# A change to a kernel

A Trainium2 kernel in Tile for eight cores. Each change is traced through the code before it is run; then its result is given, and at the end why.

## The inputs

From the reference program:

~~~python
kernel_name = 'mk_flamingo_gated_d2_seqx_r8_74a391'
~~~

The reference program's inputs, by name, type and shape, before any split over the cores:

~~~text
x: bfloat16 [8, 128, 128]
ctx_1024: bfloat16 [8, 120, 128]
g_xattn: bfloat16 [2]
g_ffn: bfloat16 [2]
L0_xattn_ln_gamma: bfloat16 [128]
L0_xattn_ln_beta: bfloat16 [128]
L0_xattn_w_q: bfloat16 [128, 1024]
L0_xattn_w_kv: bfloat16 [128, 2048]
L0_xattn_w_out: bfloat16 [1024, 128]
L0_xattn_b_out: bfloat16 [128]
L0_xattn_gate: bfloat16 [1]
L0_ffn_gate_w: bfloat16 [128, 8]
L0_ffn_gate_b: bfloat16 [8]
L0_ffn_w1: bfloat16 [8, 128, 256]
L0_ffn_b1: bfloat16 [8, 256]
L0_ffn_w2: bfloat16 [8, 256, 128]
L0_ffn_b2: bfloat16 [8, 128]
L1_xattn_Wq: bfloat16 [128, 128]
L1_xattn_bq: bfloat16 [128]
L1_xattn_Wk: bfloat16 [128, 128]
L1_xattn_bk: bfloat16 [128]
L1_xattn_Wv: bfloat16 [128, 128]
L1_xattn_bv: bfloat16 [128]
L1_ffn_Wr1: bfloat16 [128, 32]
L1_ffn_br1: bfloat16 [32]
L1_ffn_Wr2: bfloat16 [32, 8]
L1_ffn_br2: bfloat16 [8]
L1_ffn_Ws1: bfloat16 [128, 512]
L1_ffn_bs1: bfloat16 [512]
L1_ffn_Ws2: bfloat16 [512, 128]
L1_ffn_bs2: bfloat16 [128]
L1_ffn_We1: bfloat16 [8, 128, 512]
L1_ffn_be1: bfloat16 [8, 512]
L1_ffn_We2: bfloat16 [8, 512, 128]
L1_ffn_be2: bfloat16 [8, 128]
~~~

## The kernel

This version passes the check below.

~~~python
import concourse.bass as bass
from concourse import mybir
from concourse.libnrt import (
    PhysicalAddress,
    get_dma_mask_from_physical,
    logical_to_physical_core_id,
)
from concourse.masks import make_identity
ALL8 = ("core_a", "core_b", "hbm")
BF = mybir.dt.bfloat16
F32 = mybir.dt.float32
ACT = mybir.ActivationFunctionType
ALU = mybir.AluOpType
AX = mybir.AxisListType
EPS = 1e-5
def input_shard_spec():
    return {"x": (ALL8, None, None), "ctx_1024": (ALL8, None, None)}
def gather_and_store(tc, out, mine, landing):
    nc = tc.nc
    with tc.collective(replica_groups=[list(range(8))], shared_outs=[landing[:]], sems=1) as cc:
        (recv,) = cc.sems
        for arm in tc.SwitchCoreId([mybir.EngineType.Pool]):
            rank = arm.logical % 8
            base = arm.logical - rank
            phys = [logical_to_physical_core_id(base + r, arm.node_id_4, trn_type="TRN2") for r in range(8)]
            root = phys[0]
            if rank == 0:
                total = 2 * sum(bin(get_dma_mask_from_physical(p, root)).count("1") for p in phys[1:])
                cc.wait_entry_barrier(synchronizes=[landing[:]])
                cc.wait_inc(recv, total, acquire=[landing[:]])
            else:
                pa = PhysicalAddress.from_phys(root, node_id=arm.node_id_4)
                for h in range(2):
                    cc.remote_dma(
                        landing[:, rank - 1, h * 128:(h + 1) * 128], mine[h * 64:(h + 1) * 64, :],
                        remote_sem=recv, pid=pa.pnc, routing_id=pa.rid,
                        dma_engine_mask=get_dma_mask_from_physical(arm.pa.phys, root),
                    )
        for h, eng in enumerate((nc.sync, nc.scalar)):
            eng.dma_start(out=out[0, :, :].rearrange("(i h) c -> h i c", h=2)[h], in_=mine[h * 64:(h + 1) * 64, :])
        nc.sync.dma_start(out=out[1:8, :, :].rearrange("r (i h) c -> i r (h c)", h=2), in_=landing[:])
def kernel(tc, ins, outs):
    nc = tc.nc
    with (
        tc.tile_pool(name="w", bufs=1) as W,
        tc.tile_pool(name="ps", bufs=1, space=bass.MemoryType.PSUM) as PS,
    ):
        E = mybir.EngineType
        with tc.manual_schedule(engines={E.PE, E.Activation, E.DVE, E.Pool, E.SP}):
            mine, landing = layers(tc, ins, W, PS)
        gather_and_store(tc, outs[0], mine, landing)
def layers(tc, ins, W, PS):
    nc = tc.nc
    V, S, PE, G = nc.vector, nc.scalar, nc.tensor, nc.gpsimd
    def w(shape, name, dt=BF):
        return W.tile(shape, dt, name=name, tag=name)
    def bank(i, name, shape=(128, 512), dt=F32):
        return PS.tile(list(shape), dt, name=name, tag=f"b{i}")
    col = lambda ap: ap.rearrange("(p o) -> p o", o=1)
    row = lambda ap: ap.rearrange("(o n) -> o n", o=1)
    xin = w([128, 128], "xin")
    x0 = w([128, 128], "x0", F32)
    order = w([128, 128], "order")
    ctx = w([120, 128], "ctx")
    wq = w([128, 1024], "wq")
    wkv = w([128, 2048], "wkv")
    wo = w([128, 8, 128], "wo")
    gw = w([128, 8], "gw")
    w1 = w([128, 8, 256], "w1")
    w2 = w([128, 8, 2, 128], "w2")
    aq = w([128, 128], "aq")
    ak = w([128, 128], "ak")
    av = w([128, 128], "av")
    wr1 = w([128, 128], "wr1")
    wr2 = w([128, 8], "wr2")
    ws1 = w([128, 512], "ws1")
    ws2 = w([128, 4, 128], "ws2")
    we1 = w([128, 8, 512], "we1")
    we2 = w([128, 8, 4, 128], "we2")
    cols = w([128, 4], "cols")
    br1 = w([128, 1], "br1")
    b1 = w([128, 256], "b1")
    be1 = w([128, 512], "be1")
    rows = w([1, 8 + 8 + 8 + 128 * 2], "rows")
    b2 = w([128, 128], "b2")
    be2 = w([128, 128], "be2")
    zero = w([128, 256], "zero")
    ones = w([128, 128], "ones")
    ident = w([128, 128], "ident")
    eps128 = w([128, 1], "eps128", F32)
    epst2 = w([128, 1], "epst2", F32)
    landing = w([64, 7, 256], "landing")
    vaug = w([120, 16, 65], "vaug")
    wfB = w([128, 128], "wfB")
    v1 = w([120, 129], "v1")
    nc.sync.dma_start(out=xin[:], in_=ins["x"][0])
    nc.scalar.dma_start(out=ctx[:], in_=ins["ctx_1024"][0])
    nc.gpsimd.dma_start(out=cols[:, 0:1], in_=col(ins["L0_xattn_ln_gamma"][:]))
    nc.gpsimd.dma_start(out=cols[:, 1:2], in_=col(ins["L0_xattn_ln_beta"][:]))
    V.memset(zero[:], 0.0)
    V.memset(ones[:], 1.0)
    V.memset(eps128[:], EPS * 128 * 128)
    V.memset(epst2[:], EPS * EPS)
    V.memset(vaug[:, :, 64:65], 1.0)
    V.memset(v1[:, 128:129], 1.0)
    V.memset(wr1[:], 0.0)
    V.memset(wr2[:], 0.0)
    V.memset(br1[:], 0.0)
    V.memset(br1[32:33, :], 1.0)
    V.memset(wfB[:], 0.0)
    wkv_in, wq_in = ins["L0_xattn_w_kv"], ins["L0_xattn_w_q"]
    nc.sync.dma_start(out=wkv[:, 0:512], in_=wkv_in[:, 0:512])
    nc.scalar.dma_start(out=wq[:, 0:512], in_=wq_in[:, 0:512])
    nc.sync.dma_start(out=wkv[:, 512:1024], in_=wkv_in[:, 512:1024])
    nc.sync.dma_start(out=wq[:, 512:1024], in_=wq_in[:, 512:1024])
    nc.sync.dma_start(out=wkv[:, 1024:2048], in_=wkv_in[:, 1024:2048])
    S.preload_act_table_set("natural_log_exp_and_others")
    make_identity(nc, ident[:])
    G.tensor_copy(order[:].rearrange("t (h i) -> t h i", h=2), ident[:].rearrange("t (i h) -> t h i", h=2))
    nc.gpsimd.dma_start(out=rows[:, 0:2], in_=row(ins["g_xattn"][:]))
    nc.gpsimd.dma_start(out=rows[:, 2:4], in_=row(ins["g_ffn"][:]))
    nc.gpsimd.dma_start(out=rows[:, 4:5], in_=row(ins["L0_xattn_gate"][:]))
    nc.gpsimd.dma_start(out=rows[:, 24:152], in_=row(ins["L0_xattn_b_out"][:]))
    G.memset(b1[:], 0.0)
    G.memset(b2[:], 0.0)
    nc.gpsimd.dma_start(out=b1[0:8, :], in_=ins["L0_ffn_b1"][:])
    nc.gpsimd.dma_start(out=gw[:], in_=ins["L0_ffn_gate_w"][:])
    nc.gpsimd.dma_start(out=rows[:, 8:16], in_=row(ins["L0_ffn_gate_b"][:]))
    nc.gpsimd.dma_start(out=cols[:, 3:4], in_=col(ins["L1_xattn_bk"][:]))
    nc.gpsimd.dma_start(out=b2[0:8, :], in_=ins["L0_ffn_b2"][:])
    nc.gpsimd.dma_start(out=cols[:, 2:3], in_=col(ins["L1_xattn_bq"][:]))
    nc.gpsimd.dma_start(out=rows[:, 152:280], in_=row(ins["L1_xattn_bv"][:]))
    G.memset(be1[:], 0.0)
    G.memset(be2[:], 0.0)
    nc.gpsimd.dma_start(out=be1[0:8, :], in_=ins["L1_ffn_be1"][:])
    nc.gpsimd.dma_start(out=be1[8:9, :], in_=row(ins["L1_ffn_bs1"][:]))
    nc.gpsimd.dma_start(out=wr1[:, 0:32], in_=ins["L1_ffn_Wr1"][:])
    nc.gpsimd.dma_start(out=wr2[0:32, :], in_=ins["L1_ffn_Wr2"][:])
    nc.gpsimd.dma_start(out=br1[0:32, :], in_=col(ins["L1_ffn_br1"][:]))
    nc.gpsimd.dma_start(out=wr2[32:33, :], in_=row(ins["L1_ffn_br2"][:]))
    nc.gpsimd.dma_start(out=be2[0:8, :], in_=ins["L1_ffn_be2"][:])
    nc.gpsimd.dma_start(out=be2[8:9, :], in_=row(ins["L1_ffn_bs2"][:]))
    G.memset(ws1[0:1, 0:1], 0.0)
    G.memset(landing[:], 0.0)
    nc.sync.dma_start(out=wo[:], in_=ins["L0_xattn_w_out"].rearrange("(t p) c -> p t c", p=128))
    nc.sync.dma_start(out=ak[:], in_=ins["L1_xattn_Wk"][:])
    nc.sync.dma_start(out=aq[:], in_=ins["L1_xattn_Wq"][:])
    nc.sync.dma_start(out=w1[:], in_=ins["L0_ffn_w1"].rearrange("e c h -> c e h"))
    nc.sync.dma_start(out=w2[:], in_=ins["L0_ffn_w2"].rearrange("e (p j) c -> p e (j c)", j=2))
    nc.sync.dma_start(out=av[:], in_=ins["L1_xattn_Wv"][:])
    nc.sync.dma_start(out=ws1[:], in_=ins["L1_ffn_Ws1"][:])
    nc.sync.dma_start(out=we1[:], in_=ins["L1_ffn_We1"].rearrange("e c h -> c e h"))
    nc.sync.dma_start(out=ws2[:], in_=ins["L1_ffn_Ws2"].rearrange("(p j) c -> p (j c)", j=4))
    nc.sync.dma_start(out=we2[:], in_=ins["L1_ffn_We2"].rearrange("e (p j) c -> p e (j c)", j=4))
    one1 = ones[0:1, :]
    dm = bank(7, "dm")
    def idle(n, cols_=256, t=dm):
        for _ in range(n):
            PE.matmul(t[:, 0:cols_], zero[:, 0:128], zero[:, 0:cols_], start=True, stop=True)
    def ln_stats(x, name):
        st = w([128, 6], name + "_st", F32)
        V.bn_stats(st[:], x)
        mv = w([128, 2], name + "_mv", F32)
        V.bn_aggr(mv[:], st[:])
        return mv
    def ln_apply(x, mv, rs, name, cols_=None):
        xn = w([128, 128], name + "_xn")
        V.tensor_scalar(xn[:], x, mv[:, 0:1], rs[:], ALU.subtract, ALU.mult)
        tp = bank(0, name + "_tp", (128, 128), BF)
        PE.transpose(tp[:], xn[:], (cols_ or ident)[:])
        return tp
    def ln_center(x, tot, name, b):
        sq = w([128, 128], name + "_sq")
        ss = w([128, 1], name + "_ss", F32)
        S.activation(sq[:], x[:], ACT.Square, accum_out=ss[:])
        nd = w([128, 1], name + "_nd", F32)
        V.scalar_tensor_tensor(nd[:], tot[:], tot[:], eps128[:], ALU.mult, ALU.subtract, reverse1=True)
        xc = w([128, 128], name + "_xc")
        V.tensor_scalar(xc[:], x[:], 128.0, tot[:], ALU.mult, ALU.subtract)
        tp = bank(b, name + "_tp", (128, 128), BF)
        PE.transpose(tp[:], xc[:], ident[:])
        xcT = w([128, 128], name + "_xcT")
        V.tensor_copy(xcT[:], tp[:])
        return xcT, ss, nd
    def ln_scale(xcT, ss, nd, name, b):
        lv = w([128, 1], name + "_lv", F32)
        S.activation(lv[:], ss[:], ACT.Ln, scale=128.0, bias=nd[:])
        rs = w([128, 1], name + "_rs")
        S.activation(rs[:], lv[:], ACT.Exp, scale=-0.5)
        R = bank(b, name + "_R", (128, 128))
        PE.matmul(R[:], rs[:].to_broadcast([128, 128]), ident[:], start=True, stop=True)
        xT = w([128, 128], name + "_xT")
        V.tensor_tensor(xT[:], xcT[:], R[:], ALU.mult)
        return xT
    idle(11)
    mv = ln_stats(xin[:], "ln0")
    ctp = bank(6, "ctp", (128, 120), BF)
    PE.transpose(ctp[:], ctx[:], ident[0:120, 0:120])
    ctxT = w([128, 120], "ctxT")
    V.tensor_copy(ctxT[:], ctp[:])
    lv = w([128, 1], "lv0", F32)
    S.activation(lv[:], mv[:, 1:2], ACT.Ln, scale=1.0 + EPS, bias=epst2[:])
    rs = w([128, 1], "rs0", F32)
    S.activation(rs[:], lv[:], ACT.Exp, scale=-0.5)
    xp = bank(5, "xp", (128, 128))
    PE.matmul(xp[:], order[:], xin[:], start=True, stop=True)
    sum0 = w([128, 1], "sum0", F32)
    S.activation(x0[:], xp[:], ACT.Copy, accum_out=sum0[:])
    idle(2)
    kT = w([128, 8, 120], "kT")
    qT = w([128, 8, 128], "qT")
    kps = [bank(1, "kp0"), bank(2, "kp1")]
    def k_mm(t):
        for j in range(4):
            p = 4 * t + j
            PE.matmul(kps[t][:, j * 120:(j + 1) * 120], wkv[:, p * 128:(p + 1) * 128], ctxT[:], start=True, stop=True)
    def k_copy(t):
        S.copy(kT[:, 4 * t:4 * t + 4, :], kps[t][:, 0:480].rearrange("p (j k) -> p j k", k=120))
    k_mm(0)
    tp = ln_apply(xin[:], mv, rs, "ln0", order)
    k_copy(0)
    k_mm(1)
    xT = w([128, 128], "xT0")
    V.tensor_scalar(xT[:], tp[:], cols[:, 0:1], cols[:, 1:2], ALU.mult, ALU.add)
    qps = []
    for i in range(4):
        qp = bank(3 + i, f"qp{i}")
        qps.append(qp)
        for j in range(2):
            p = 2 * i + j
            PE.matmul(qp[:, j * 128:(j + 1) * 128], wq[:, p * 128:(p + 1) * 128], xT[:], start=True, stop=True)
    def q_copy(i, copy):
        copy(qT[:, 2 * i:2 * i + 2, :], qps[i][:, 0:256].rearrange("p (j k) -> p j k", k=128))
    k_copy(1)
    q_copy(0, V.tensor_copy)
    q_copy(1, S.copy)
    q_copy(2, V.tensor_copy)
    nmean0 = w([128, 1], "nmean0", F32)
    V.tensor_scalar(nmean0[:], sum0[:], -1.0 / 128, None, ALU.mult)
    q_copy(3, S.copy)
    sps = {}
    nmax = w([128, 4, 4], "nmax")
    pT = w([120, 4, 512], "pT")
    half = [slice(0, 64), slice(64, 128)]
    def s_mm(t, b):
        for par in range(2):
            sps[2 * t + par] = bank(b[par], f"sp{2 * t + par}")
        for j in range(4):
            for par in range(2):
                r = half[par]
                PE.matmul(sps[2 * t + par][:, j * 120:(j + 1) * 120], qT[r, 4 * t + j, :], kT[r, 4 * t + j, :], start=True, stop=True)
    def s_max(g):
        V.tensor_reduce(nmax[:, g, :], sps[g][:, 0:480].rearrange("p (j k) -> p j k", k=120), AX.X, ALU.max, negate=True)
    vps = {}
    def v_mm(t, b):
        vps[t] = bank(b, f"vp{t}")
        PE.matmul(vps[t][0:120, :], ctxT[:], wkv[:, 1024 + 512 * t:1536 + 512 * t], start=True, stop=True)
    def v_copy(t):
        S.copy(vaug[:, 8 * t:8 * t + 8, 0:64], vps[t][0:120, :].rearrange("p (h d) -> p h d", d=64))
    sts = {}
    def st_mm(t, b):
        for par in range(2):
            sts[2 * t + par] = bank(b[par], f"st{2 * t + par}")
        for j in range(4):
            for par in range(2):
                r = half[par]
                PE.matmul(sts[2 * t + par][0:120, j * 128:(j + 1) * 128], kT[r, 4 * t + j, :], qT[r, 4 * t + j, :],
                          start=(j == 0), stop=False, skip_group_check=True)
    def inject(g, parts=1):
        for j in range(4):
            PE.matmul(sts[g][0:120, j * 128:(j + 1) * 128], nmax[:, g, j:j + 1].to_broadcast([128, 120]), ident[:],
                      start=False, stop=(j == 3), skip_group_check=True)
        n = 512 // parts
        for i in range(parts):
            S.activation(pT[:, g, i * n:(i + 1) * n], sts[g][0:120, i * n:(i + 1) * n], ACT.Exp, scale=0.125)
    ops = {}
    rds = {}
    oT = w([128, 8, 128], "oT")
    def e_of(p, par):
        g, j = 2 * (p // 4) + par, p % 4
        return pT[:, g, j * 128:(j + 1) * 128]
    oN = w([128, 8, 2, 64], "oN")
    heads = [[(p, 0) for p in range(4)], [(p, 1) for p in range(4)], [(4, 0), (4, 1), (5, 0), (5, 1)],
             [(6, 0), (6, 1), (7, 0), (7, 1)]]
    oNs = [oN[:, 0:4, 0, :], oN[:, 0:4, 1, :], oN[:, 4:6, :, :].rearrange("p a b d -> p (a b) d"),
           oN[:, 6:8, :, :].rearrange("p a b d -> p (a b) d")]
    def av_mm(g, b):
        ops[g] = bank(b, f"op{g}")
        for j, (p, par) in enumerate(heads[g]):
            PE.matmul(ops[g][:, j * 65:(j + 1) * 65], e_of(p, par), vaug[:, 2 * p + par, :], start=True, stop=True)
    def o_rec(g):
        rds[g] = w([128, 4], f"rd{g}", F32)
        V.reciprocal(rds[g][:], ops[g][:, 0:260].rearrange("p (j d) -> p j d", d=65)[:, :, 64])
    def o_mul(g):
        V.tensor_tensor(oNs[g], ops[g][:, 0:260].rearrange("p (j d) -> p j d", d=65)[:, :, 0:64],
                        rds[g][:].rearrange("p (j o) -> p j o", o=1).to_broadcast([128, 4, 64]), ALU.mult)
    def o_tr(p0, n, b, copy):
        otp = bank(b, f"otp{p0}", (128, n * 128), BF)
        for j in range(n):
            PE.transpose(otp[:, j * 128:(j + 1) * 128], oN[:, p0 + j, :, :].rearrange("p a d -> p (a d)"), ident[:])
        copy(oT[:, p0:p0 + n, :].rearrange("p a k -> p (a k)"), otp[:])
    def z_mm(p):
        PE.matmul(zp[:, 0:128], oT[:, p, :], wo[:, p, :], start=False, stop=(p == 7))
    v_mm(0, 7)
    v_copy(0)
    s_mm(0, (1, 0))
    s_max(0)
    v_mm(1, 3)
    v_copy(1)
    s_mm(1, (5, 2))
    s_max(1)
    st_mm(0, (6, 7))
    inject(0)
    s_max(2)
    inject(1)
    s_max(3)
    st_mm(1, (1, 0))
    inject(2)
    av_mm(0, 4)
    o_rec(0)
    o_mul(0)
    inject(3, 2)
    av_mm(1, 3)
    o_rec(1)
    o_mul(1)
    dmB = bank(6, "dmB")
    idle(2, 256, dmB)
    zp = bank(7, "zp")
    PE.matmul(zp[:, 128:133], one1, rows[:, 0:5], start=True, stop=True)
    ge = w([128, 5], "ge", F32)
    av_mm(2, 5)
    o_rec(2)
    S.activation(ge[:], zp[:, 128:133], ACT.Exp, scale=2.0)
    x0c = w([128, 128], "x0c", F32)
    S.activation(x0c[:], x0[:], ACT.Identity, bias=nmean0[:])
    av_mm(3, 2)
    o_mul(2)
    o_rec(3)
    V.tensor_scalar(ge[:], ge[:], 1.0, None, ALU.add)
    o_tr(0, 4, 1, S.copy)
    o_mul(3)
    PE.matmul(zp[:, 0:128], one1, rows[:, 24:152], start=True, stop=False)
    o_tr(4, 2, 0, S.copy)
    gr = w([128, 5], "gr", F32)
    V.reciprocal(gr[:], ge[:])
    idle(2, 256, dmB)
    o_tr(6, 1, 4, S.copy)
    o_tr(7, 1, 3, V.tensor_copy)
    for p in range(8):
        z_mm(p)
    gt = w([128, 5], "gt", F32)
    V.tensor_scalar(gt[:], gr[:], -2.0, 1.0, ALU.mult, ALU.add)
    g0 = w([128, 1], "g0", F32)
    V.tensor_tensor(g0[:], gt[:, 0:1], gt[:, 4:5], ALU.mult)
    hg = w([128, 1], "hg", F32)
    V.tensor_scalar(hg[:], gt[:, 3:4], 0.5, None, ALU.mult)
    x1 = w([128, 128], "x1", F32)
    sum1 = w([128, 1], "sum1", F32)
    V.scalar_tensor_tensor(x1[:], zp[:, 0:128], g0[:], x0c[:], ALU.mult, ALU.add, accum_out=sum1[:])
    c1 = bank(3, "c1")
    PE.matmul(c1[:, 0:120], ak[:], ctxT[:], start=True, stop=True)
    PE.matmul(c1[:, 128:256], aq[:], ident[:], start=True, stop=True)
    w1v = w1[:].rearrange("c e (p j) -> c e j p", j=2)
    b1v = b1[:].rearrange("e (p j) -> e j p", j=2)
    def pick(e):
        return ident[:, e:e + 1].to_broadcast([128, 128])
    hps = [bank((1, 2, 4, 5)[b], f"hp{b}") for b in range(4)]
    for b in range(4):
        for i in range(4):
            e, j = 2 * b + i // 2, i % 2
            PE.matmul(hps[b][:, i * 128:(i + 1) * 128], b1v[:, j, :], pick(e), start=(i == 0), stop=False, skip_group_check=True)
    cen1 = ln_center(x1, sum1, "ln1", 0)
    y0 = {}
    def f0_yb(t, es_):
        for i, e in enumerate(es_):
            y0[e] = t[:, i * 128:(i + 1) * 128]
            PE.matmul(y0[e], pick(e), b2[:], start=(i == 0), stop=False, skip_group_check=True)
    f0_yb(bank(7, "y01"), (0, 1))
    xT1 = ln_scale(*cen1, "ln1", 6)
    k1T = w([128, 120], "k1T")
    S.activation(k1T[:], c1[:, 0:120], ACT.Identity, bias=cols[:, 3:4])
    aqT = w([128, 128], "aqT")
    S.copy(aqT[:], c1[:, 128:256])
    lg = bank(0, "lg")
    PE.matmul(lg[:, 0:8], one1, rows[:, 8:16], start=True, stop=False)
    f0_yb(bank(3, "y23"), (2, 3))
    PE.matmul(lg[:, 0:8], xT1[:], gw[:], start=False, stop=True)
    h0 = w([128, 4, 512], "h0")
    nm = w([128, 1], "nm", F32)
    V.tensor_reduce(nm[:], lg[:, 0:8], AX.X, ALU.max, negate=True)
    m8 = w([128, 8], "m8", F32)
    V.max(m8[:], lg[:, 0:8])
    ee = w([128, 8], "ee", F32)
    es = w([128, 1], "es", F32)
    we = w([128, 8], "we", F32)
    def f0_main(b):
        for i in range(4):
            e, j = 2 * b + i // 2, i % 2
            PE.matmul(hps[b][:, i * 128:(i + 1) * 128], w1v[:, e, j, :], xT1[:], start=False, stop=(i == 3), skip_group_check=True)
    def f0_y(e):
        for j in range(2):
            k = 2 * (e % 2) + j
            PE.matmul(y0[e], h0[:, e // 2, k * 128:(k + 1) * 128], w2[:, e, j, :], start=False, stop=(j == 1), skip_group_check=True)
    def f0_step(acc, e):
        nxt = w([128, 128], f"acc{e}", F32)
        V.scalar_tensor_tensor(nxt[:], y0[e], we[:, e:e + 1], acc[:], ALU.mult, ALU.add)
        return nxt
    for b in range(4):
        f0_main(b)
    V.tensor_scalar(h0[:, 0, :], hps[0][:], 0.0, None, ALU.max)
    S.activation(ee[:], lg[:, 0:8], ACT.Exp, bias=nm[:], accum_out=es[:])
    S.activation(h0[:, 1, :], hps[1][:], ACT.Relu)
    rr = w([128, 1], "rr", F32)
    V.reciprocal(rr[:], es[:])
    V.scalar_tensor_tensor(we[:], lg[:, 0:8], m8[:, 1:2], ee[:], ALU.is_ge, ALU.mult)
    V.tensor_scalar(h0[:, 3, 256:512], hps[3][:, 256:512], 0.0, None, ALU.max)
    V.tensor_scalar(we[:], we[:], rr[:], gt[:, 2:3], ALU.mult, ALU.mult)
    S.activation(h0[:, 2, :], hps[2][:], ACT.Relu)
    S.activation(h0[:, 3, 0:256], hps[3][:, 0:256], ACT.Relu)
    ysc = w([128, 5, 128], "ysc")
    summed = {1: 0, 3: 1, 4: 2, 5: 3, 6: 4}
    def f0_dve(e):
        V.tensor_scalar(ysc[:, summed[e], :], y0[e], we[:, e:e + 1], None, ALU.mult)
    def f0_act(e):
        S.mul(ysc[:, summed[e], :], y0[e], we[:, e:e + 1])
    f0_yb(bank(6, "y45"), (4, 5))
    f0_y(0)
    f0_y(1)
    f0_y(2)
    f0_y(3)
    accA = f0_step(x1, 0)
    f0_dve(1)
    f0_act(3)
    accA = f0_step(accA, 2)
    f0_yb(bank(1, "y67"), (6, 7))
    f0_y(4)
    f0_y(5)
    f0_act(4)
    f0_act(5)
    f0_y(6)
    f0_y(7)
    f0_dve(6)
    accA = f0_step(accA, 7)
    c2 = bank(4, "c2")
    PE.matmul(c2[:, 0:120], aqT[:], k1T[:], start=True, stop=True)
    PE.matmul(c2[0:1, 128:248], cols[:, 2:3], k1T[:], start=True, stop=True)
    PE.matmul(c2[0:120, 256:384], ones[0:1, 0:120], rows[:, 152:280], start=True, stop=False)
    PE.matmul(c2[0:120, 256:384], ctxT[:], av[:], start=False, stop=True)
    zs = bank(2, "zs")
    for i in range(5):
        PE.matmul(zs[:, 0:128], ident[:], ysc[:, i, :], start=(i == 0), stop=(i == 4))
    x2 = w([128, 128], "x2", F32)
    sum2 = w([128, 1], "sum2", F32)
    V.scalar_tensor_tensor(x2[:], zs[:, 0:128], 1.0, accA[:], ALU.mult, ALU.add, accum_out=sum2[:])
    we1v = we1[:].rearrange("c e (p j) -> c e j p", j=4)
    ws1v = ws1[:].rearrange("c (p j) -> c j p", j=4)
    be1v = be1[:].rearrange("e (p j) -> e j p", j=4)
    hqs = {}
    def f1_bias(e, b):
        hqs[e] = bank(b, f"hq{e}")
        for j in range(4):
            PE.matmul(hqs[e][:, j * 128:(j + 1) * 128], be1v[:, j, :], pick(e), start=(j == 0), stop=False, skip_group_check=True)
    ws2g = w([128, 4, 128], "ws2g")
    G.tensor_scalar(ws2g[:], ws2[:], gt[:, 3:4], None, ALU.mult)
    s1 = bank(6, "s1")
    s1t = bank(0, "s1t")
    f1_bias(8, 5)
    cen2 = ln_center(x2, sum2, "ln2", 0)
    f1_bias(0, 1)
    xT2 = ln_scale(*cen2, "ln2", 7)
    gk = w([128, 120], "gk")
    S.copy(gk[:], c2[:, 0:120])
    bk = w([1, 120], "bk")
    S.copy(bk[:], c2[0:1, 128:248])
    S.mul(v1[:, 0:128], c2[0:120, 256:384], gt[0:120, 1:2])
    PE.matmul(s1[:, 0:120], one1, bk[:], start=True, stop=False)
    PE.matmul(s1t[0:120, 0:128], bk[:], one1, start=True, stop=False)
    PE.matmul(s1[:, 0:120], xT2[:], gk[:], start=False, stop=True)
    PE.matmul(s1t[0:120, 0:128], gk[:], xT2[:], start=False, stop=False)
    f1_bias(2, 2)
    f1_bias(3, 7)
    nm1 = w([128, 1], "nm1")
    V.tensor_reduce(nm1[:], s1[:, 0:120], AX.X, ALU.max, negate=True)
    PE.matmul(s1t[0:120, 0:128], nm1[:].to_broadcast([128, 120]), ident[:], start=False, stop=True)
    p1 = w([120, 128], "p1")
    S.activation(p1[:], s1t[0:120, 0:128], ACT.Exp, scale=float(128 ** -0.5))
    f1_bias(4, 6)
    o1 = bank(3, "o1")
    PE.matmul(o1[:, 0:129], p1[:], v1[:], start=True, stop=True)
    rd1 = w([128, 1], "rd1", F32)
    V.reciprocal(rd1[:], o1[:, 128:129])
    x3 = w([128, 128], "x3", F32)
    sum3 = w([128, 1], "sum3", F32)
    V.scalar_tensor_tensor(x3[:], o1[:, 0:128], rd1[:], x2[:], ALU.mult, ALU.add, accum_out=sum3[:])
    f1_bias(1, 4)
    idle(4, 256, bank(0, "dm3"))
    xT3 = ln_scale(*ln_center(x3, sum3, "ln3", 3), "ln3", 0)
    f1_bias(5, 3)
    h1 = w([128, 9, 512], "h1")
    def f1_main(e):
        for j in range(4):
            lw = we1v[:, e, j, :] if e < 8 else ws1v[:, j, :]
            PE.matmul(hqs[e][:, j * 128:(j + 1) * 128], lw, xT3[:], start=False, stop=(j == 3), skip_group_check=True)
    def silu(e):
        S.activation(h1[:, e, :], hqs[e][:], ACT.Silu)
    yq = {}
    def f1_y(e, t, i, start):
        yq[e] = t[:, i * 128:(i + 1) * 128]
        for j in range(4):
            rw = we2[:, e, j, :] if e < 8 else ws2g[:, j, :]
            PE.matmul(yq[e], h1[:, e, j * 128:(j + 1) * 128], rw, start=(start and j == 0), stop=(j == 3), skip_group_check=True)
    V.tensor_copy(wfB[:, 8:9], gt[:, 3:4])
    r1 = bank(0, "r1")
    PE.matmul(r1[:, 0:128], wr1[:], xT3[:], start=True, stop=True)
    f1_main(8)
    silu(8)
    r1s = w([128, 128], "r1s")
    V.tensor_scalar(r1s[:], r1[:, 0:128], br1[:], 0.0, ALU.add, ALU.max)
    f1_main(0)
    silu(0)
    l1 = bank(0, "l1")
    PE.matmul(l1[:, 0:8], r1s[:], wr2[:], start=True, stop=True)
    lr = l1[:, 0:8]
    n8 = w([128, 8], "n8", F32)
    V.max(n8[:], lr)
    d8 = w([128, 8], "d8", F32)
    V.tensor_scalar(d8[:], n8[:], n8[:, 0:1], None, ALU.subtract)
    f1_main(1)
    t8 = w([128, 8], "t8", F32)
    S.activation(t8[:], d8[:], ACT.Tanh, scale=0.5)
    silu(1)
    f1_main(2)
    silu(2)
    mh = w([128, 8], "mh", F32)
    V.tensor_scalar(mh[:], lr, n8[:, 1:2], hg[:], ALU.is_ge, ALU.mult)
    sg = w([128, 8], "sg", F32)
    V.tensor_scalar(sg[:], lr, n8[:, 0:1], 2.0, ALU.is_ge, ALU.mult)
    dn8 = w([128, 8], "dn8", F32)
    V.tensor_scalar(dn8[:], t8[:], -1.0, 1.0, ALU.mult, ALU.add)
    ms = w([128, 8], "ms", F32)
    V.scalar_tensor_tensor(ms[:], sg[:], -1.0, mh[:], ALU.add, ALU.mult)
    rd8 = w([128, 8], "rd8", F32)
    V.reciprocal(rd8[:], dn8[:])
    e8 = w([128, 8], "e8", F32)
    s8 = w([128, 1], "s8", F32)
    V.scalar_tensor_tensor(e8[:], t8[:], 1.0, rd8[:], ALU.add, ALU.mult, accum_out=s8[:])
    ed = w([128, 1], "ed", F32)
    V.tensor_scalar(ed[:], e8[:, 0:1], e8[:, 1:2], 0.25, ALU.subtract, ALU.mult)
    rs8 = w([128, 1], "rs8", F32)
    V.reciprocal(rs8[:], s8[:])
    f1_main(3)
    ya = bank(5, "ya")
    f1_y(8, ya, 0, True)
    f1_main(4)
    th = w([128, 1], "th", F32)
    S.activation(th[:], ed[:], ACT.Tanh, scale=rs8[:])
    silu(3)
    silu(4)
    f1_y(0, ya, 1, False)
    f1_bias(6, 1)
    f1_main(6)
    f1_main(5)
    silu(5)
    silu(6)
    wf = w([128, 8], "wf", F32)
    V.scalar_tensor_tensor(wf[:], ms[:], th[:], mh[:], ALU.mult, ALU.add)
    def step(acc, e, name):
        nxt = w([128, 128], name, F32)
        V.scalar_tensor_tensor(nxt[:], yq[e], wf[:, e:e + 1], acc[:], ALU.mult, ALU.add)
        return nxt
    acc = step(x3, 0, "accy0")
    V.tensor_copy(wfB[:, 0:8], wf[:])
    yb = bank(2, "yb")
    f1_y(1, yb, 0, True)
    f1_y(2, yb, 1, False)
    wfT = bank(0, "wfT", (128, 128), BF)
    PE.transpose(wfT[:], wfB[:], ident[:])
    ys = w([128, 2, 128], "ys")
    V.tensor_tensor(ys[:], yb[:, 0:256].rearrange("p (e c) -> p e c", e=2),
                    wf[:, 1:3].rearrange("p (e o) -> p e o", o=1).to_broadcast([128, 2, 128]), ALU.mult)
    wfTs = w([128, 128], "wfTs")
    V.tensor_copy(wfTs[:], wfT[:])
    f1_bias(7, 4)
    f1_main(7)
    silu(7)
    f1_y(3, bank(7, "y3"), 0, True)
    for i in range(2):
        PE.matmul(yq[8], ident[:], ys[:, i, :], start=False, stop=False, skip_group_check=True)
    PE.matmul(yq[8], wfTs[:], be2[:], start=False, stop=True, skip_group_check=True)
    f1_y(4, bank(6, "y4"), 0, True)
    f1_y(5, bank(3, "y5"), 0, True)
    acc = step(acc, 3, "accy3")
    acc8 = w([128, 128], "accy8", F32)
    V.tensor_scalar(acc8[:], yq[8], nmean0[:], None, ALU.subtract)
    acc = step(acc, 5, "accy5")
    acc8 = step(acc8, 4, "accy4")
    f1_y(6, bank(1, "y6x"), 0, True)
    acc = step(acc, 6, "accy6")
    tot = w([128, 128], "tot", F32)
    V.tensor_tensor(tot[:], acc[:], acc8[:], ALU.add)
    f1_y(7, bank(4, "y7x"), 0, True)
    mine = w([128, 128], "mine")
    V.scalar_tensor_tensor(mine[:], yq[7], wf[:, 7:8], tot[:], ALU.mult, ALU.add)
    return mine, landing
~~~

## The check

Each version is built for the chip and then run in the instruction-level simulator with its race detector on. The run must end, and the outputs must be finite and agree with the reference within bounds. A version can fail by a data race, a semaphore race, a deadlock, NaN or inf, wrong values, a read of memory that it has not written, or a refusal by the build. The simulator fills memory that was never written with NaN and refuses most reads of bytes that still belong to an earlier tile. Tile gives a tile its slot at its first write; tiles of one tag take their slots in the order in which the code first writes them, while other ready work may be reordered; a deadlock over slots is found when the kernel is built. The race detector takes semaphore waits and drains, with what follows from them, as order. Queue order serves between TensorE's matmuls and transposes, except in the row-tile case below; on another engine it does not order a compute instruction's write after an earlier compute instruction's read, whatever the distance. It also counts as data races, when nothing orders them, two engines on one PSUM bank and 32-partition quadrant, reads included; two matmuls from different row tiles of one tiling mode into one bank and quadrant; and two Pool instructions in which different Q7 cores both read or both write the same 16 partitions, the cores being counted from each operand's start partition. A wait on an engine's compute instruction covers its earlier compute instructions. Most reads of SBUF or PSUM bytes last written under another tensor's name are refused, padding included.

## Change 1, to the kernel above

~~~diff
--- before.py
+++ after.py
@@ -75,7 +75,10 @@
     wr2 = w([128, 8], "wr2")
     ws1 = w([128, 512], "ws1")
     ws2 = w([128, 4, 128], "ws2")
-    we1 = w([128, 8, 512], "we1")
+    we1 = w([128, 6, 512], "we1")
+    we1x = w([128, 2, 512], "we1x")
+    first = w([128, 2, 512], "first")
+    brow = w([1, 2, 512], "brow")
     we2 = w([128, 8, 4, 128], "we2")
     cols = w([128, 4], "cols")
     br1 = w([128, 1], "br1")
@@ -142,14 +145,19 @@
     nc.gpsimd.dma_start(out=be2[8:9, :], in_=row(ins["L1_ffn_bs2"][:]))
     G.memset(ws1[0:1, 0:1], 0.0)
     G.memset(landing[:], 0.0)
+    G.tensor_tensor(we1x[:], we1x[:], first[:], ALU.subtract)
+    G.tensor_copy(we1x[0:1, :, :], brow[:])
     nc.sync.dma_start(out=wo[:], in_=ins["L0_xattn_w_out"].rearrange("(t p) c -> p t c", p=128))
     nc.sync.dma_start(out=ak[:], in_=ins["L1_xattn_Wk"][:])
     nc.sync.dma_start(out=aq[:], in_=ins["L1_xattn_Wq"][:])
     nc.sync.dma_start(out=w1[:], in_=ins["L0_ffn_w1"].rearrange("e c h -> c e h"))
     nc.sync.dma_start(out=w2[:], in_=ins["L0_ffn_w2"].rearrange("e (p j) c -> p e (j c)", j=2))
     nc.sync.dma_start(out=av[:], in_=ins["L1_xattn_Wv"][:])
+    nc.sync.dma_start(out=we1x[:], in_=ins["L1_ffn_We1"][6:8, :, :].rearrange("e c h -> c e h"))
+    nc.sync.dma_start(out=first[:], in_=ins["L1_ffn_We1"][6:8, 0:1, :].rearrange("e o h -> o e h").to_broadcast([128, 2, 512]))
+    nc.sync.dma_start(out=brow[:], in_=ins["L1_ffn_be1"][6:8, :].rearrange("(o e) h -> o e h", o=1))
     nc.sync.dma_start(out=ws1[:], in_=ins["L1_ffn_Ws1"][:])
-    nc.sync.dma_start(out=we1[:], in_=ins["L1_ffn_We1"].rearrange("e c h -> c e h"))
+    nc.sync.dma_start(out=we1[:], in_=ins["L1_ffn_We1"][0:6, :, :].rearrange("e c h -> c e h"))
     nc.sync.dma_start(out=ws2[:], in_=ins["L1_ffn_Ws2"].rearrange("(p j) c -> p (j c)", j=4))
     nc.sync.dma_start(out=we2[:], in_=ins["L1_ffn_We2"].rearrange("e (p j) c -> p e (j c)", j=4))
     one1 = ones[0:1, :]
@@ -453,6 +461,7 @@
     sum2 = w([128, 1], "sum2", F32)
     V.scalar_tensor_tensor(x2[:], zs[:, 0:128], 1.0, accA[:], ALU.mult, ALU.add, accum_out=sum2[:])
     we1v = we1[:].rearrange("c e (p j) -> c e j p", j=4)
+    we1xv = we1x[:].rearrange("c e (p j) -> c e j p", j=4)
     ws1v = ws1[:].rearrange("c (p j) -> c j p", j=4)
     be1v = be1[:].rearrange("e (p j) -> e j p", j=4)
     hqs = {}
@@ -496,11 +505,18 @@
     idle(4, 256, bank(0, "dm3"))
     xT3 = ln_scale(*ln_center(x3, sum3, "ln3", 3), "ln3", 0)
     f1_bias(5, 3)
+    xT3b = w([128, 128], "xT3b")
+    G.tensor_copy(xT3b[:], xT3[:])
+    G.memset(xT3b[0:1, :], 1.0)
     h1 = w([128, 9, 512], "h1")
     def f1_main(e):
         for j in range(4):
             lw = we1v[:, e, j, :] if e < 8 else ws1v[:, j, :]
             PE.matmul(hqs[e][:, j * 128:(j + 1) * 128], lw, xT3[:], start=False, stop=(j == 3), skip_group_check=True)
+    def f1_whole(e, b):
+        hqs[e] = bank(b, f"hq{e}")
+        for j in range(4):
+            PE.matmul(hqs[e][:, j * 128:(j + 1) * 128], we1xv[:, e - 6, j, :], xT3b[:], start=True, stop=True)
     def silu(e):
         S.activation(h1[:, e, :], hqs[e][:], ACT.Silu)
     yq = {}
@@ -557,8 +573,7 @@
     silu(3)
     silu(4)
     f1_y(0, ya, 1, False)
-    f1_bias(6, 1)
-    f1_main(6)
+    f1_whole(6, 1)
     f1_main(5)
     silu(5)
     silu(6)
@@ -573,6 +588,7 @@
     yb = bank(2, "yb")
     f1_y(1, yb, 0, True)
     f1_y(2, yb, 1, False)
+    f1_whole(7, 4)
     wfT = bank(0, "wfT", (128, 128), BF)
     PE.transpose(wfT[:], wfB[:], ident[:])
     ys = w([128, 2, 128], "ys")
@@ -580,8 +596,6 @@
                     wf[:, 1:3].rearrange("p (e o) -> p e o", o=1).to_broadcast([128, 2, 128]), ALU.mult)
     wfTs = w([128, 128], "wfTs")
     V.tensor_copy(wfTs[:], wfT[:])
-    f1_bias(7, 4)
-    f1_main(7)
     silu(7)
     f1_y(3, bank(7, "y3"), 0, True)
     for i in range(2):
~~~

### Trace

1. The hunks, in the diff's order.
   - `we1` shrinks from `[128, 8, 512]` to `[128, 6, 512]`. New tags in pool `W` are `we1x` `[128, 2, 512]`, `first` `[128, 2, 512]` and `brow` `[1, 2, 512]`, all bf16.
   - After `G.memset(landing[:], 0.0)` come two Pool instructions: a `tensor_tensor` subtract over `we1x` and `first`, and a `tensor_copy` of `brow` into partition 0 of `we1x`.
   - Below them in the sync block are three new DMAs, into `we1x`, `first` and `brow`. The `we1` load takes experts 0 to 5.
   - A view `we1xv` is added.
   - `xT3b` is added, with a Pool copy of `xT3` and a Pool memset of partition 0 to 1.0, along with a function `f1_whole(e, b)`.
   - `f1_bias(6, 1)` and `f1_main(6)` become `f1_whole(6, 1)`.
   - `f1_whole(7, 4)` is added after `f1_y(2, yb, 1, False)`, and `f1_bias(7, 4)` with `f1_main(7)` is removed.

2. Space. `we1` goes from 8192 to 6144 bytes per partition. The additions are `we1x` 2048, `first` 2048, `brow` 2048 and `xT3b` 256. Net growth is 4352 bytes. The large weights in `W` come to roughly 45 KiB against about 208 KiB usable, so space closes.

3. The intended algebra. `xT3` is a centred row times a scale, so its sum over the 128 channels is zero up to rounding. Subtracting row 0 of an expert's weights from every row therefore leaves the product unchanged and makes row 0 zero. Row 0 can then carry the bias `be1[e]`, against a 1.0 in row 0 of `xT3b`. The idea holds if `we1x` ends as (weights minus first row) with row 0 replaced by the bias. That needs the order: load `we1x`, `first` and `brow`, then subtract, then copy.

4. Who writes `we1x`, `first` and `brow` before the first read? The first mention after allocation is `G.tensor_tensor(we1x[:], we1x[:], first[:], ALU.subtract)`. Between the `w(...)` calls and this line no memset or DMA names any of the three; the `V.memset` lines cover `zero`, `ones`, `eps128`, `epst2`, `vaug`, `v1`, `wr1`, `wr2`, `br1` and `wfB`, and the `G.memset` lines cover `b1`, `b2`, `be1`, `be2`, `ws1[0:1, 0:1]` and `landing`. The DMA `nc.sync.dma_start(out=first[:], ...)` is several lines further down.

5. Can the dependency tracking put the later loads ahead of the subtract? Dependencies come from the access history, recorded as instructions are traced. At the subtract the history of `first` is empty, so no read-after-write edge exists. When the DMA into `first` is traced, it finds an earlier read and becomes a write after that read, so it waits for the subtract. The DMA into `we1x` likewise follows both Pool instructions, as a write after their writes. `G.memset(ws1[0:1, 0:1], 0.0)` followed by the `ws1` load uses this same direction on purpose: a Pool write that holds a DMA back. Being on another queue gives the loads no head start; the edges run from the Pool instructions to the loads.

6. What does the subtract read, then? Tile gives `first` its slot at its first write, and that write is the later DMA. The subtract reads `first` with nothing written under that name. `we1x` as `in0` is also unwritten, since its first write is this instruction's own output. `brow` is in the same state one line later. This is a read of memory never written, on every schedule. If the bytes are read as NaN, the subtract puts NaN into all of `we1x`.

7. Where would the kernel go if the read were let through? The DMA into `we1x` rewrites all 128 partitions by 1024 elements with the raw weights, covering NaN and bias row alike. `f1_whole` would then use the raw row 0 against 1.0: it adds `We1[e, 0, h]` in place of the bias and drops channel 0's product. Experts 6 and 7 would get wrong values. That is a second fault, behind the first.

8. The operands of the new Pool lines. All sit in SBUF, and every output starts at partition 0. GpSimd supports the two-input subtract of bf16 tiles used here; two-input elementwise work is slower there than on VectorE, as the Trainium skill's GPSIMD page says. The `tensor_copy` to `we1x[0:1]` touches partitions of core 0, which core 0 also wrote in the subtract. In the same way `G.memset(xT3b[0:1, :], 1.0)` follows a copy that starts at partition 0, so the core split agrees. No cross-core clash appears.

9. The DMAs. `first` takes a `[1, 2, 512]` DRAM view broadcast over 128 partitions; a source may repeat, and the destination's outer dimension is 128 partitions. `brow` is `[1, 2, 512]` on both sides. No dtype cast shows, as neighbouring loads of the same input tensors go into bf16 tiles from the same queue. These close.

10. PSUM for `f1_whole(6, 1)`. Bank 1 held `hq0`; `silu(0)` is already written above, so its read orders the reuse. Four matmuls with `start=True, stop=True` write disjoint columns 0-127, 128-255, 256-383 and 384-511. Each clears the bank's bits but accumulates nothing later, so the data stays. Indices `e - 6` are 0 and 1, inside `we1x`.

11. PSUM for `f1_whole(7, 4)`. Bank 4 held `hq1`, whose reader `silu(1)` comes well before. The move ahead of the `wfT` transpose puts no reader behind it on PE. `silu(7)` still follows, and `y7x` takes bank 4 after that. The tag order of b4 stays `hq1`, `hq7`, `y7x`. No cycle appears.

12. Weighing. The only certain fault met first is the Pool subtract reading `first` and `we1x` (then `brow`) before any instruction writes them; its consumers stand above its producers in program order. The wrong weights of step 7 come second. The forecast is a failure by a read of never-written memory; a report of NaN from that same read is the nearest alternative.

Verdict before the run: it reads memory that it has not written, or goes out of bounds (chance of passing: 3 in 100).

### Result

The version read memory that it had not written, or went out of bounds.

~~~text
concourse.bass_interp.WorkerFailure: Worker process crashed during simulation: 1 (exit code 1), 2 (exit code 1), 3 (exit code 1), 4 (exit code 1), 5 (exit code 1), 6 (exit code 1), 7 (exit code 1), 8 (exit code 1)
Worker 1 raised RuntimeError: Attempt to read data for sbuf tensor we1x_120 (id: 24) accessed memory that's uninitialized
(The other workers' errors are in this exception's `raised`, and on stderr.)
~~~

## Trying a fix

Steps 4 to 6 found it. The sbuf tensor `we1x_120` (id: 24), read uninitialized on worker 1, is `in0` of the subtract. Both Pool lines must follow the three loads; placed there, they also cure step 7's overwrite by raw weights.

~~~diff
--- before.py
+++ after.py
@@ -146,6 +146,4 @@
     G.memset(ws1[0:1, 0:1], 0.0)
     G.memset(landing[:], 0.0)
-    G.tensor_tensor(we1x[:], we1x[:], first[:], ALU.subtract)
-    G.tensor_copy(we1x[0:1, :, :], brow[:])
     nc.sync.dma_start(out=wo[:], in_=ins["L0_xattn_w_out"].rearrange("(t p) c -> p t c", p=128))
     nc.sync.dma_start(out=ak[:], in_=ins["L1_xattn_Wk"][:])
@@ -157,4 +155,6 @@
     nc.sync.dma_start(out=first[:], in_=ins["L1_ffn_We1"][6:8, 0:1, :].rearrange("e o h -> o e h").to_broadcast([128, 2, 512]))
     nc.sync.dma_start(out=brow[:], in_=ins["L1_ffn_be1"][6:8, :].rearrange("(o e) h -> o e h", o=1))
+    G.tensor_tensor(we1x[:], we1x[:], first[:], ALU.subtract)
+    G.tensor_copy(we1x[0:1, :, :], brow[:])
     nc.sync.dma_start(out=ws1[:], in_=ins["L1_ffn_Ws1"][:])
     nc.sync.dma_start(out=we1[:], in_=ins["L1_ffn_We1"][0:6, :, :].rearrange("e c h -> c e h"))
~~~

The subtract now waits for `we1x` and `first`, and the copy for `brow`, so every read has a writer and the bias row survives. No load waits on these Pool lines, so no cycle arises. Space and bank order stay unchanged. The remaining risk is numerical: the differences are rounded to bf16, and the channels of bf16 `xT3` sum only nearly to zero. That affects only experts 6 and 7, so passing is likely. Chance of passing: 88 in 100.

The patched version passed the check.

The run confirms that the move cures the fault, with the whole change kept; it was not run on a chip. It adds no order beyond what the data need, apart from Pool's later lines standing behind these loads. The cause's "Both Pool lines must follow the three loads" is too strong: the subtract needs only `we1x` and `first`, the copy the subtract and `brow`. The size of the rounding error is not shown, only that the outputs stay within bounds.

## Why change 1 failed

The rule that decides the case is that, outside a run-time loop, a read takes its data only from writes made above it; it comes from the code's order and Tile's access tracking. Before the change nothing transformed these weights: the one `we1` load stood above every use, so the matmuls waited for it.

A chip would be harmed too: experts 6 and 7 would get step 7's wrong values (not run).

The trace in hindsight. The forecast was right, and by the real cause. Steps 4 to 6 decided it. The message settles step 12's doubt between an unwritten read and a NaN report. Step 7's second fault is absent from the patched version, because the same move cures it.

Step 2's net growth of 4352 bytes holds: the four new tiles add 6400 and `we1` gives back 2048. Its sentence "The large weights in `W` come to roughly 45 KiB" is too high: `wkv`, `wq`, `wo`, `w1`, `w2`, `we1`, `we2`, `ws1` and `ws2` come to 32768 bytes, 32 KiB, after the change, or 38 KiB with `we1x`, `first` and `brow`. Space closes all the same.

Step 9's "from the same queue" holds for `L1_ffn_We1` but not for `L1_ffn_be1`: `be1` is loaded by `nc.gpsimd`, `brow` by `nc.sync`. The build and the run accepted the `brow` load.

To carry over. When a change adds an instruction that reads a tile, in place or not, check that it stands in the code below the writes, DMAs included, that supply the bytes it reads, since Tile orders a load written later after the read and not before it.
